# A change to a kernel

A Trainium2 kernel in raw Bass. Each change is traced through the code before it is run; then its result is given, and at the end why.

## The inputs

From the reference program:

~~~python
kernel_name = 'mk_vit_tower_cls_d2_tok_img768_r4_384d76'
~~~

The reference program's inputs, by name, type and shape:

~~~text
x: float32 [4, 3, 512, 192]
cls_tok: float32 [1, 1, 192]
L0_tok_freq_bands: float32 [6]
L0_tok_W: float32 [192, 6912]
L0_attn_norm1_w: float32 [192]
L0_attn_w_in: float32 [192, 780]
L0_attn_conv_w: float32 [384, 4]
L0_attn_w_bc: float32 [384, 96]
L0_attn_D_skip: float32 [6]
L0_attn_w_out: float32 [384, 192]
L0_attn_norm2_w: float32 [192]
L0_attn_ff_w1: float32 [192, 768]
L0_attn_ff_b1: float32 [768]
L0_attn_ff_w2: float32 [768, 192]
L0_attn_ff_b2: float32 [192]
L0_ffn_ln1_g: float32 [192]
L0_ffn_ln1_b: float32 [192]
L0_ffn_in_proj_w: float32 [576, 192]
L0_ffn_in_proj_b: float32 [576]
L0_ffn_out_proj_w: float32 [192, 192]
L0_ffn_out_proj_b: float32 [192]
L0_ffn_ln2_g: float32 [192]
L0_ffn_ln2_b: float32 [192]
L0_ffn_router_w: float32 [8, 192]
L0_ffn_router_b: float32 [8]
L0_ffn_w1: float32 [8, 192, 768]
L0_ffn_b1: float32 [8, 768]
L0_ffn_w2: float32 [8, 768, 192]
L0_ffn_b2: float32 [8, 192]
L1_attn_W: float32 [4, 192, 192]
L1_attn_b: float32 [4, 192]
L1_attn_bn_gamma: float32 [4, 192]
L1_attn_bn_beta: float32 [4, 192]
L1_attn_bn_mean: float32 [4, 192]
L1_attn_bn_var: float32 [4, 192]
L1_ffn_gumbel_weights: float32 [3]
L1_ffn_n1l_g: float32 [192]
L1_ffn_n1l_b: float32 [192]
L1_ffn_n1s_g: float32 [192]
L1_ffn_n1s_b: float32 [192]
L1_ffn_w_qkv: float32 [192, 576]
L1_ffn_w_proj: float32 [192, 192]
L1_ffn_b_proj: float32 [192]
L1_ffn_n2l_g: float32 [192]
L1_ffn_n2l_b: float32 [192]
L1_ffn_n2s_g: float32 [192]
L1_ffn_n2s_b: float32 [192]
L1_ffn_w_fc1: float32 [192, 768]
L1_ffn_b_fc1: float32 [768]
L1_ffn_w_fc2: float32 [768, 192]
L1_ffn_b_fc2: float32 [192]
~~~

## The kernel

This version passes the check below. Parts that the changes do not touch are left out, as marked.

~~~python
from contextlib import ExitStack
import numpy as np
import concourse.bass as bass
from concourse import mybir
ALU = mybir.AluOpType
ACT = mybir.ActivationFunctionType
F32 = mybir.dt.float32
F16 = mybir.dt.float16
I32 = mybir.dt.int32
X = mybir.AxisListType.X
BATCH, SEQ, D = 4, 512, 192
T = SEQ + 1
NT = BATCH * T
TT = 114
NTILE = NT // TT
CW = 3 * TT
NCH = NT // CW
DH = D // 2
NW = SEQ * 3 * D * BATCH // (BATCH * SEQ)
NB2 = 12
HEADS, HD = 12, 16
FF = 4 * D
NF = FF // 128
EXPERTS = 8
DIN, SH, ST, SP = 384, 6, 8, 64
L = 57
# ... lines 27 to 33 stand in the diff
HALF_PI = 1.5707963
CONST = {}
def _constants():
    p = np.arange(128)
# ... lines 38 to 50 left out
    at, cols = 0, []
# ... lines 52 to 59 left out
        self.eng, self.sem, self.n = eng, sem, 0
# ... lines 61 to 67 left out
class Core:
    def __init__(self, nc, ins):
        self.nc, self.ins, self.sems = nc, ins, []
        self.stored = nc.alloc_semaphore("out_stored")
        self.pair = [nc.alloc_psum_tensor(f"banks{2 * i}{2 * i + 1}", [128, 1024], F32) for i in range(4)]
        self.bank = [self.pair[i // 2][:, i % 2 * 512:(i % 2 + 1) * 512] for i in range(8)]
    def sem(self, name):
        self.sems.append(self.nc.alloc_semaphore(name))
        return self.sems[-1]
# ... lines 77 to 81 left out
    def sb(self, ctx, name, shape, dt=F32):
        return ctx.enter_context(self.nc.sbuf_tensor(name, shape, dt))
    def const(self, name, rows=128):
        at, n = CONST[name]
# ... lines 86 to 92 left out
def layer_buffers(c, ctx):
    c.xN = c.sb(ctx, "xN", [128, NTILE, D])
    c.xT = c.sb(ctx, "xT", [128, 2, NT])
# ... lines 96 to 100 left out
def tok_features(c):
# ... lines 102 to 105 left out
    NTOK, HALF, TILES = BATCH * SEQ, BATCH * SEQ // 2, BATCH * SEQ // 256
    steps = [(hf, k, f) for hf in range(2) for k in range(NCC) for f in range(6 if k < NCC - 1 else 3)]
# ... lines 108 to 110 left out
    for n, (hf, k, f) in enumerate(steps[:per]):
# ... lines 112 to 114 left out
    at = per - 5
# ... lines 116 to 125 left out
    def jobs_at(n):
        return [i for i, j in enumerate(jobs) if j[0] == n]
    order = [j[1:] for j in jobs]
    with ExitStack() as ctx:
        wT = c.sb(ctx, "tok_wT", [128, 2, NCC, NB2, D], F16)
# ... lines 131 to 134 left out
        fm = c.sb(ctx, "turns", [128, 2, HALF], I32)
# ... lines 136 to 145 left out
        turns, vown = c.sem("angle_turns"), c.sem("angle_own")
# ... lines 147 to 171 left out
        with nc.Block() as block:
            @block.sync
            def _(sp):
# ... lines 175 to 192 left out
                for hf in range(2):
                    sp.wait_ge(h_v, 2 * (hf + 1))
                    sp.wait_ge(h_s, 2 * (hf + 1))
# ... lines 196 to 198 left out
                sp.wait_ge(cls_in, 16 * BATCH)
                sp.wait_ge(h_in, 16 * (len(seg[0]) + len(seg[1])))
            @block.tensor
            def _(pe):
                idn, idw = c.const("ident"), c.const("ident", DH)[:, 0:DH]
                def turn(i):
                    kind, a, k = order[i]
                    if i >= 4:
                        evicted(pe, i - 4)
                    bank = c.bank[4 + i % 4]
                    if kind == "raw":
                        c0, m = CC[k]
                        if k == 0:
                            pe.wait_ge(raw_in[a % 2], 16 * (a // 2 + 1))
                        for i in range(4):
                            src = raw[:, a % 2, i, c0:c0 + m]
                            ins = pe.transpose(bank[0:m, i * 128:(i + 1) * 128], src, idn)
                            if m < 128:
                                ins = pe.matmul(bank[m:2 * m, i * 128:(i + 1) * 128], src, idn, start=True, stop=True)
                    else:
                        m, f = CC[a][1], k
                        if f == 0:
                            pe.wait_ge(w_in[a % 2], 16 * (a // 2 + 1))
                        for q in range(2):
                            for o in range(2):
                                dst = slice((q * 2 + o) * DH, (q * 2 + o + 1) * DH)
                                if m == 128:
                                    s = 6 * q + f
                                    ins = pe.transpose(bank[:, dst], w[:, a % 2, o, s:s + 127 * NB2 + 1:NB2], idw)
                                else:
                                    s = 6 * q + 2 * f
                                    pe.transpose(bank[0:m, dst], w[:, a % 2, o, s:s + (m - 1) * NB2 + 1:NB2], idw)
                                    s += 1
                                    ins = pe.matmul(bank[m:2 * m, dst], w[:, a % 2, o, s:s + (m - 1) * NB2 + 1:NB2],
                                                    idw, start=True, stop=True)
                    ins.then_inc(tp, 1)
# ... lines 235 to 258 left out
            def _(dve):
                own = Own(dve, vown)
                def turns_of(n):
                    hf, k, f = steps[n]
                    if f == 0:
                        last = max(order.index(("raw", 2 * hf + b, k)) for b in range(2))
                        evicted(dve, last)
                    dve.tensor_scalar(fm[:, n % 2, :], rT[:, k, hf * HALF:(hf + 1) * HALF], freq_col(k, f), None,
                                      ALU.mult).then_inc(turns, 1)
                def rest_of(n):
                    hf, k, f = steps[n]
                    dve.wait_ge(turns, n + 1)
# ... lines 271 to 291 left out
                def write_h(hf):
                    dve.wait_ge(fused, (hf + 1) * per)
                    if hf:
# ... lines 295 to 322 left out
            def _(act):
                def load_w(k):
                    cols = slice(CC[k][0] * NB2, (CC[k][0] + CC[k][1]) * NB2)
# ... lines 326 to 328 left out
                def copy_out(i):
# ... lines 330 to 332 left out
                    if kind == "raw":
                        act.copy(rT[:, k, a * SEQ:(a + 1) * SEQ], bank[:, :]).then_inc(raw_out, 1)
# ... lines 335 to 339 left out
                def write_h(hf):
                    act.wait_ge(fused, (hf + 1) * per)
                    if hf:
# ... lines 343 to 351 left out
                for n in range(N):
# ... lines 353 to 362 left out
                    act.copy(fh[:, s, :, 0, :], feat[:, s, :, :]).then_inc(fhigh, 1)
# ... lines 364 to 369 left out
                for n, (t, p, tile, r, m) in enumerate(seg[1]):
# ... lines 371 to 382 left out
    for i in range(NTILE):
        own.did(dve.bn_aggr(mv[0:TT, i, :], st[0:TT, i, :]))
    own.wait()
class Split:
# ... lines 387 to 393 stand in the diff
    nc = c.nc
    with ExitStack() as ctx:
        st = c.sb(ctx, name + "_st", [128, NTILE, 6])
        mv = c.sb(ctx, name + "_mv", [128, NTILE, 2])
# ... lines 398 to 409 left out
        both = bool(outer and kind)
        sc = c.sb(ctx, name + "_sc", [128, 2, NTILE])
        shift_ready, x_ready = c.sem(name + "_shift"), c.sem(name + "_x_ready")
        if split:
            spans = [[(0, 0, 128)], [(0, 128, 64), (64, 128, 64)]]
        else:
            spans = [[(0, 0, DH)], [(0, DH, DH)]]
# ... lines 417 to 422 stand in the diff
            def _(sp):
                for i, g in enumerate((gains or []) + (biases or [])):
                    at = i if i < halves else 2 + i - halves
# ... lines 426 to 431 left out
            def copy_out(eng, par):
                if n_dma:
                    eng.wait_ge(gb_in, 16 * n_dma)
                for n in range(2 * NCH):
                    if n % 2 != par:
                        continue
                    ch, o = divmod(n, 2)
                    if split and par == 0 and ch:
# ... lines 440 to 442 left out
                    dst, ps = out[0:rows, o, ch * CW:(ch + 1) * CW], c.bank[n % 8][0:rows, 0:CW]
                    g, b = gb[0:rows, half, o:o + 1], gb[0:rows, 2 + half, o:o + 1]
                    if par == 0:
                        if not gains:
                            ins = eng.tensor_copy(dst, ps)
                        elif biases:
                            ins = eng.tensor_scalar(dst, ps, g, b, ALU.mult, ALU.add)
                        else:
                            ins = eng.tensor_scalar(dst, ps, g, None, ALU.mult)
                    else:
                        if not gains:
                            ins = eng.activation(dst, ps, ACT.Copy)
                        elif biases:
                            ins = eng.activation(dst, ps, ACT.Identity, bias=b, scale=g)
                        else:
                            ins = eng.activation(dst, ps, ACT.Copy, scale=g)
                    ins.then_inc(ev[par], 1)
                    if split and par == 1:
                        eng.wait_ge(ev[0], ch + 1)
                        eng.wait_ge(ev[1], ch + 1)
                        cols = slice(ch * CW, (ch + 1) * CW)
                        eng.copy(split.h[:, 0:2, cols], split.x[:, :, cols]).then_inc(high, 1)
            def low_part(eng, ch, o):
                eng.wait_ge(high, ch + 1)
                cols, r = slice(ch * CW, (ch + 1) * CW), (128, 64)[o]
                eng.tensor_tensor(split.h[0:r, 2 + o, cols], split.x[0:r, o, cols], split.h[0:r, o, cols],
                                  ALU.subtract).then_inc(low[o], 1)
# ... lines 470 to 475 stand in the diff
            def _(dve):
                own = Own(dve, own_s)
                done = 0
# ... lines 479 to 496 left out
                elif outer:
# ... lines 498 to 529 left out
                if split:
# ... lines 531 to 543 left out
            def _(pe):
                for n in range(2 * NCH):
                    ch, o = divmod(n, 2)
# ... lines 547 to 555 left out
def mixer(c):
    with ExitStack() as ctx:
        sg = c.sb(ctx, "gate_silu", [128, 3, NT])
        vT = c.sb(ctx, "u_T", [128, 3, NT])
# ... lines 560 to 566 left out
        with ExitStack() as inner:
            mixer_responses(c, inner, coef, gs, ab, zx, de, vT, raw)
        acT = c.sb(ctx, "C_start_T", [96, NT])
        place = [c.xT[:, o, :].bitcast(F16) for o in range(2)]
        half = Halves()
        half.b = place[0][0:112, 0:NT]
        half.ch = place[0][0:112, NT:2 * NT]
        half.cl = place[1][0:48, 0:NT]
        half.spare = place[1][0:48, NT:2 * NT]
        half.wh = c.sb(ctx, "B_end_high", [128, NBC * 96], F16)
        half.wl = c.sb(ctx, "B_end_low", [L, NBC * 96], F16)
# ... lines 578 to 585 left out
def to_tokens(c, name, loads, terms, row, into=None, spike=None):
# ... lines 587 to 590 left out
    with nc.Block() as block:
        @block.sync
        def _(sp):
            for dst, src in loads:
                sp.dma_start(dst, src).then_inc(w_in, 16)
# ... lines 596 to 623 left out
def mixer_project(c, sg, vT, coef):
# ... lines 625 to 627 left out
    with ExitStack() as ctx:
# ... lines 629 to 640 left out
        with nc.Block() as block:
# ... lines 642 to 693 left out
            def _(dve):
# ... lines 695 to 702 left out
                def convolve(m, b):
                    o = vT[:, m, b * T:(b + 1) * T]
                    dve.wait_ge(ev[0], 3 * (m * BATCH + b + 1))
# ... lines 706 to 744 left out
def mixer_responses(c, ctx, coef, gs, ab, zx, de, vT, raw):
    nc = c.nc
    W = L + 2
    g = c.sb(ctx, "G", [128, 2, L, W])
# ... lines 749 to 766 left out
    with nc.Block() as block:
# ... lines 768 to 813 left out
        def _(act):
            for n, (q, t0) in enumerate(jobs):
# ... lines 816 to 820 left out
                if i is not None:
                    act.wait_ge(done, i + 1)
                    act.copy(raw[0:L, bc_range(i)], c.bank[6 + i % 2][0:L, 0:per[i] * 96]).then_inc(moved, 1)
# ... lines 824 to 866 left out
def mixer_bc(c, ctx, raw, gs, ab, zx, acT, half):
# ... lines 868 to 882 left out
    with nc.Block() as block:
# ... lines 884 to 913 left out
        def _(act):
# ... lines 915 to 918 left out
            for n in range(len(jobs)):
                kind, cols, ps = job(n)
                if n == len(jobs) - 1:
                    act.wait_ge(bwd, 2)
                    act.copy(half.wh[0:L, :], bwf).then_inc(bwh, 1)
                    act.copy(half.wh[64:64 + L, :], bwf).then_inc(bwh, 1)
                act.wait_ge(tp, n + 1)
                if kind == 0:
                    act.copy(half.b[0:48, cols], ps[0:48]).then_inc(high, 1)
                elif kind == 1:
                    act.copy(half.ch[0:48, cols], ps[0:48]).then_inc(high, 1)
                    act.copy(half.ch[64:112, cols], ps[0:48]).then_inc(high, 1)
                else:
                    act.copy(acT[:, cols], ps[0:96]).then_inc(acd, 1)
        @block.vector
        def _(dve):
# ... lines 935 to 952 left out
            def low_part(n):
                kind, cols, ps = job(n)
                dve.wait_ge(high, n - 4 if kind == 0 else 5 + 2 * (n - 9))
                if kind == 0:
                    dst, hi = half.b[64:112, cols], half.b[0:48, cols]
                else:
                    dst, hi = half.cl[:, cols], half.ch[0:48, cols]
                dve.tensor_tensor(dst, ps[0:48], hi, ALU.subtract).then_inc(low, 1)
# ... lines 961 to 970 left out
def mixer_chain(c, ctx, sg, vT, gs, acT, half, de):
# ... lines 972 to 991 left out
    N = NBC
    steps = [(ch, b, b * NC1 + ch) for ch in range(NC1) for b in range(BATCH)]
    last = N - BATCH
    with nc.Block() as block:
# ... lines 996 to 1003 left out
        def _(pool):
            pool.memset(u[32:64, :, :], 0.0).then_inc(init, 1)
            pool.memset(wh[32:64, :, :, :], 0.0).then_inc(init, 1)
            pool.memset(mask[32:64, :], 0.0).then_inc(init, 1)
            pool.wait_ge(init, 3)
            pool.tensor_copy(mask[0:48, :], c.const("h48", 48)).then_inc(init, 1)
            pool.wait_ge(init, 4)
            pool.tensor_copy(mask[64:112, :], c.const("h48", 48)).then_inc(init, 1)
            pool.wait_ge(init, 5)
# ... lines 1013 to 1036 left out
        def _(act):
            act.wait_ge(init, 2)
            act.wait_ge(a3_set, 1)
            for n in range(N):
                act.wait_ge(u_t, n + 1)
                if n >= 2:
                    act.wait_ge(y_done, n - 1)
                    act.wait_ge(s_done, min(n - 1, last))
                act.copy(u[0:L, n % 2, :], c.bank[n % 2][0:L, 0:DIN]).then_inc(u_high, 1)
                bc_ = steps[n][2]
                for k in range(3):
                    r = slice(32 * k, 32 * k + 32)
                    act.copy(a3[r, n % 2, k, :], acT[r, bc_ * L:(bc_ + 1) * L]).then_inc(ac_ready, 1)
                act.wait_ge(wt_ready, n + 1)
                for r in (0, LOW):
                    act.copy(wh[r:r + L, n % 2, :, :], wt[:, n % 2, :, :]).then_inc(wt_high, 1)
        @block.tensor
        def _(pe):
# ... lines 1055 to 1071 left out
            for n, (ch, b, bc_) in enumerate(steps):
# ... lines 1073 to 1077 left out
                if ch:
                    pe.wait_ge(s_ready, n - BATCH + 1)
# ... lines 1080 to 1112 left out
        def _(dve):
# ... lines 1114 to 1136 left out
            for n, (ch, b, bc_) in enumerate(steps):
                if n + 1 < N:
                    prepare(n + 1)
                if n < last:
                    dve.wait_ge(s_done, n + 1)
                    if ch >= 2:
                        dve.wait_ge(y_done, n - BATCH + 1)
# ... lines 1144 to 1155 left out
def mlps(c, name, x, variants, func):
    nc = c.nc
    with ExitStack() as ctx:
# ... lines 1159 to 1165 left out
        hh = c.sb(ctx, name + "_hidden_halves", [128, 2, 2, NF, CW], F16)
# ... lines 1167 to 1180 left out
        with nc.Block() as block:
# ... lines 1182 to 1199 left out
            def split_weights(v, hi_eng, scale, lo_eng):
# ... lines 1201 to 1205 left out
                if hi_eng is not None:
                    if v >= 2:
                        hi_eng.wait_ge(down, 3 * (final[v - 2] + 1))
                    for dst, src, loaded, per in highs:
                        hi_eng.wait_ge(loaded, per * (v + 1))
                        scale(dst, src).then_inc(w_high, 1)
# ... lines 1212 to 1233 left out
            def _(pe):
# ... lines 1235 to 1249 left out
                for n, (va, v, ch) in enumerate(jobs):
# ... lines 1251 to 1254 left out
                    for i in range(3):
# ... lines 1256 to 1259 left out
                        t = slice(i * TT, (i + 1) * TT)
                        for f in range(NF):
                            def high_products():
                                return pe.matmul(ps, hh[:, n % 2, 0, f, t], w2[:, s, f, :, 0:cols],
# ... lines 1264 to 1266 left out
                            pe.matmul(ps[:, 0, :], hh[:, n % 2, 1, f, t], w2[:, s, f, 0, 0:cols],
# ... lines 1268 to 1272 left out
            def _(act):
                split_weights(0, act, lambda dst, src: act.activation(dst, src, ACT.Copy, scale=W_SCALE), None)
                for n, (va, v, ch) in enumerate(jobs):
# ... lines 1276 to 1280 left out
                    for f in range(NF):
# ... lines 1282 to 1285 left out
                        if f % 2:
                            act.wait_ge(act_done, m + 1)
                            act.copy(hh[:, n % 2, 0, f - 1:f + 1, :], hid[:, n % 2, f - 1:f + 1, :]).then_inc(high, 1)
            @block.vector
            def _(dve):
                own = Own(dve, own_s)
                split_weights(0, None, None, dve)
                def low_parts(n):
                    for f in range(0, NF, 2):
# ... lines 1295 to 1297 left out
                        dve.tensor_tensor(hh[:, n % 2, 1, f:f + 2, :], hid[:, n % 2, f:f + 2, :],
                                          hh[:, n % 2, 0, f:f + 2, :], ALU.subtract).then_inc(low, 1)
                low_parts(0)
                for n, (va, v, ch) in enumerate(jobs):
# ... lines 1302 to 1323 left out
def qkv(c, name, source, bias, q2, kT, v):
    nc = c.nc
    E2 = 64
    with ExitStack() as ctx:
        w = c.sb(ctx, name + "_w", [DH + 1, 2, 3 * D])
        wrow = c.sb(ctx, name + "_rows", [DH, 6, D]) if bias is not None else None
        parts = c.sb(ctx, name + "_parts", [128, 2, 2, HEADS, E2], F16)
        idh = c.sb(ctx, name + "_ident", [128, 128], F16)
        names = ("_w_in", "_b_in", "_set", "_w_turned", "_placed", "_proj", "_proj_v", "_high", "_low", "_again",
                 "_turned", "_k_out", "_q_out", "_v_out")
        (w_in, b_in, init, wt, placed, pqk, pv, high, low, again, turned, k_out, q_out, v_out) = (
            c.sem(name + x) for x in names)
        tiles = [(b, k) for b in range(BATCH) for k in range(len(KT))]
        N = len(tiles)
        def cols(n):
            b, k = tiles[n]
            return b * T + KT[k][0], KT[k][1]
        def turned_bank(n, z):
            return c.bank[4 + 2 * z + n % 2].bitcast(F16)
        with nc.Block() as block:
# ... lines 1344 to 1349 left out
                    sp.dma_start(w[DH:DH + 1, 1, :], bias.rearrange("(a n) -> a n", a=1)).then_inc(b_in, 16)
            @block.gpsimd
            def _(pool):
                pool.memset(parts[:, :, 0, :, :], 0.0).then_inc(init, 1)
# ... lines 1354 to 1360 stand in the diff
                    pool.wait_ge(high, n + 1)
                    for z, at in ((0, 33), (1, 16)):
                        pool.tensor_copy(parts[0:m, n % 2, z, :, at:at + HD], parts[0:m, n % 2, z, :, 0:HD]
                                         ).then_inc(again, 1)
            @block.tensor
            def _(pe):
                if bias is not None:
# ... lines 1368 to 1373 left out
                    pe.wait_ge(placed, 6)
                    pe.wait_ge(b_in, 16)
                else:
                    pe.wait_ge(w_in, 16)
                    pe.wait_ge(placed, 1)
                def project(n):
# ... lines 1380 to 1387 left out
                    ins.then_inc(pqk, 1)
                    for o in range(2):
                        r = DH + o
                        ins = pe.matmul(c.bank[2 + n % 2][0:m, 0:D], c.xT[0:r, o, at:at + m], w[0:r, o, 2 * D:3 * D],
# ... lines 1392 to 1398 stand in the diff
                    m = cols(n)[1]
                    pe.wait_ge(low, 2 * n + 2)
# ... lines 1401 to 1407 stand in the diff
                                               parts[0:m, n % 2, z, 2 * g:2 * g + 2, :].rearrange("p h e -> p (h e)"),
                                               idh[0:m, 0:m])
                        ins.then_inc(turned, 1)
            def turned_view(n, z, p0, p1):
                m = cols(n)[1]
# ... lines 1413 to 1419 stand in the diff
                        at, m = cols(n)
                        act.wait_ge(pqk, n + 1)
                        if n >= 2:
                            act.wait_ge(turned, 2 * (n - 1))
                        act.copy(parts[0:m, n % 2, :, :, 0:HD],
                                 c.bank[n % 2][0:m, 0:2 * D].rearrange("p (z h e) -> p z h e", z=2, e=HD)
                                 ).then_inc(high, 1)
                        act.wait_ge(pv, n + 1)
                        act.copy(v[0:m, b, k, :, 0:HD], c.bank[2 + n % 2][0:m, 0:D].rearrange("p (h e) -> p h e", e=HD)
                                 ).then_inc(v_out, 1)
# ... lines 1430 to 1438 stand in the diff
                    dve.memset(w[DH:DH + 1, 1, :], 0.0).then_inc(placed, 1)
                else:
                    for a in range(6):
# ... lines 1442 to 1448 stand in the diff
                        dve.wait_ge(high, n + 1)
                        ps = c.bank[n % 2][0:m, 0:2 * D].rearrange("p (z h e) -> p z h e", z=2, e=HD)
                        for z, to in ((0, 16), (1, 33)):
                            dve.tensor_tensor(parts[0:m, n % 2, z, :, to:to + HD], ps[:, z, :, :],
                                              parts[0:m, n % 2, z, :, 0:HD], ALU.subtract).then_inc(low, 1)
                    if n:
# ... lines 1455 to 1555 stand in the diff
                    half, k, _ = B_UNITS[i]
                    kn = KT[k][1]
                    pe.wait_ge(expd, n + 2)
                    if k == 0 and n:
                        pe.wait_ge(copied, 2 * g + half)
                    for hh in range(4):
                        h = 4 * j + hh
                        ins = pe.matmul(acc[32 * hh:32 * hh + 32, 0:HALF], v[0:kn, b, k, h, :],
# ... lines 1564 to 1606 stand in the diff
                    b, j = groups[n // 2]
                    act.wait_ge(summed, NK * (n + 1))
                    if n % 2:
                        act.wait_ge(copied, n)
# ... lines 1611 to 1617 stand in the diff
                    kn = KT[k][1]
                    act.wait_ge(keyed, 2 * n + 2)
                    if n >= 4:
                        act.wait_ge(summed, (n - 4) // 2 + 1)
# ... lines 1622 to 1632 stand in the diff
    i = c.ins
    mlps(c, "ff0", x, [dict(w1=i["L0_attn_ff_w1"], b1=i["L0_attn_ff_b1"], w2=i["L0_attn_ff_w2"], b2=i["L0_attn_ff_b2"],
                            terms=ALL_TERMS, n=D, gain=None, chunks=range(NCH))],
         ACT.Gelu_apprx_tanh)
def attention_layer(c, name, w_qkv, b_qkv, project):
# ... lines 1638 to 1644 stand in the diff
            attention(c, name, q2, kT, v, aT)
        project(ctx, aT)
def heads_out(c, name, aT, weights):
    nc = c.nc
    with ExitStack() as ctx:
        r = c.sb(ctx, name + "_recip", [128, 2, HEADS])
# ... lines 1651 to 1653 left out
        ones, tokens, recips, divided, turned, channels, done, added = (c.sem(name + q) for q in names)
        with nc.Block() as block:
# ... lines 1656 to 1659 left out
            def _(pe):
                for n in range(NTILE + 2):
# ... lines 1662 to 1669 left out
                    if 0 <= i < NTILE:
# ... lines 1671 to 1676 left out
                        ins.then_inc(turned, 1)
# ... lines 1678 to 1690 left out
            def _(act):
                for i in range(NTILE):
                    act.wait_ge(turned, i + 1)
                    if i >= 2:
                        act.wait_ge(done, i - 1)
                    act.copy(oT[0:DH, i % 2, :, :], c.bank[3 + i % 2][0:DH, 0:2 * TT].rearrange("p (k t) -> p k t", k=2)
                             ).then_inc(channels, 1)
            @block.vector
            def _(dve):
# ... lines 1700 to 1703 left out
                for i in range(NTILE):
# ... lines 1705 to 1708 left out
                    if i >= 2:
                        dve.wait_ge(turned, i - 1)
                    dve.tensor_tensor(o[0:TT, i % 2, :].rearrange("p (h e) -> p h e", e=HD), ps[:, :, 0:HD],
                                      r[0:TT, i % 2, :].unsqueeze(2).broadcast_to((TT, HEADS, HD)), ALU.mult
# ... lines 1713 to 1717 left out
def out_proj0(c, ctx, aT):
# ... lines 1719 to 1721 left out
    w_in, b_in, tp, placed = (c.sem("outp_w" + x) for x in ("_in", "_bias_in", "_turned", "_placed"))
    with nc.Block() as block:
# ... lines 1724 to 1731 left out
        def _(dve):
            for o in range(2):
                dve.wait_ge(tp, o + 1)
                dve.tensor_copy(w[0:DH, o, :], c.bank[o][0:DH, 0:D]).then_inc(placed, 1)
# ... lines 1736 to 1744 left out
def route(c, x, comb):
    nc = c.nc
    E = EXPERTS
    with ExitStack() as ctx:
# ... lines 1749 to 1757 left out
        w_in, tp, placed, done = c.sem("router_in"), c.sem("router_turned"), c.sem("router_placed"), c.sem("logits")
        own_s, shifted, exped = c.sem("route_own"), c.sem("logits_shifted"), c.sem("router_exp")
        chunk, biased = c.sem("logits_chunk"), c.sem("logits_biased")
        with nc.Block() as block:
# ... lines 1762 to 1766 left out
            def _(pe):
# ... lines 1768 to 1772 left out
                pe.wait_ge(placed, 2)
# ... lines 1774 to 1793 left out
            def _(dve):
                own = Own(dve, own_s)
                def wide(ap):
# ... lines 1797 to 1807 left out
                for o, k in ((0, 128), (1, 64)):
                    dve.tensor_copy(w[0:k, o, :], c.bank[1][0:k, o * E:(o + 1) * E]).then_inc(placed, 1)
# ... lines 1810 to 1813 left out
                dve.tensor_tensor(L_, L_, wide(m1), ALU.subtract).then_inc(shifted, 1)
# ... lines 1815 to 1845 left out
def spiking(c):
    nc = c.nc
    NK, S3 = len(KT), T // 3
    with ExitStack() as ctx:
# ... lines 1850 to 1855 left out
        with ExitStack() as early:
# ... lines 1857 to 1861 left out
            scaled, tp, placed = c.sem("sp_scaled"), c.sem("sp_turned"), c.sem("sp_placed")
            with nc.Block() as block:
# ... lines 1864 to 1881 left out
                def _(dve):
# ... lines 1883 to 1902 left out
                    for n in range(8):
                        w, o = divmod(n, 2)
                        dve.wait_ge(tp, n + 1)
                        dve.tensor_copy(wT[0:DH, w, o, :], c.bank[n][0:DH, 0:D]).then_inc(placed, 1)
# ... lines 1907 to 1921 left out
        with nc.Block() as block:
            @block.tensor
            def _(pe):
                for n, (kind, a, b, k) in enumerate(jobs):
# ... lines 1926 to 1928 left out
                    if kind == "kv":
                        k0, kn = KT[k]
# ... lines 1931 to 1955 left out
            def _(dve):
                for n, (kind, a, b, k) in enumerate(jobs):
                    dve.wait_ge(done, n + 1)
                    bank = c.bank[n % 8]
                    if kind == "kv":
                        kn = KT[k][1]
# ... lines 1962 to 1998 left out
    half = NTILE // 2
# ... lines 2000 to 2008 left out
    mlps(c, "last", x, variants, ACT.Gelu)
def write_out(c, out):
    nc = c.nc
    summed, stored = c.sem("out_summed"), c.stored
    with nc.Block() as block:
        @block.vector
        def _(dve):
            for k in range(3):
                s = slice(6 * k, 6 * k + 6)
                dve.tensor_tensor(c.hN[0:TT, s, :], c.hN[0:TT, s, :], c.xN[0:TT, s, :], ALU.add).then_inc(summed, 1)
        @block.sync
        def _(sp):
            view = out.rearrange("b t d -> (b t) d").rearrange("(i p) d -> p i d", p=TT)
            for k in range(3):
                s = slice(6 * k, 6 * k + 6)
                sp.wait_ge(summed, k + 1)
# ... lines 2025 to 2083 left out
    arrays, ins = {}, {}
# ... lines 2085 to 2087 left out
        ins[name] = nc.dram_tensor(f"in_{name}_dram", a.shape, _mybir.dt.from_np(a.dtype), kind="ExternalInput").ap()
# ... lines 2089 to 2092 left out
~~~

## The check

Each version is built for the chip and then run in the instruction-level simulator with its race detector on. The run must end, and the outputs must be finite and agree with the reference within bounds. A version can fail by a data race, a semaphore race, a deadlock, NaN or inf, wrong values, a read of memory that it has not written, or a refusal by the build. The simulator fills memory that was never written with NaN and refuses most reads of bytes that still belong to an earlier tile. The race detector takes semaphore waits and drains, with what follows from them, as order. Queue order serves between TensorE's matmuls and transposes, except in the row-tile case below; on another engine it does not order a compute instruction's write after an earlier compute instruction's read, whatever the distance. It also counts as data races, when nothing orders them, two engines on one PSUM bank and 32-partition quadrant, reads included; two matmuls from different row tiles of one tiling mode into one bank and quadrant; and two Pool instructions in which different Q7 cores both read or both write the same 16 partitions, the cores being counted from each operand's start partition. A wait on an engine's compute instruction covers its earlier compute instructions. Most reads of SBUF or PSUM bytes last written under another tensor's name are refused, padding included.

## Change 1, to the kernel above

~~~diff
--- before.py
+++ after.py
@@ -27,7 +27,7 @@
 NC1 = T // L
 NBC = NT // L
 LANES = NBC * SH // 2
-KT = [(k * TT, min(TT, T - k * TT)) for k in range((T + TT - 1) // TT)]
+KT = [(k * 104, min(104, T - k * 104)) for k in range(5)]
 W_SCALE = 64.0
 MAGIC = 12582912.0
 TWO_PI = 6.283185
@@ -387,7 +387,7 @@
     def __init__(self, c, ctx, name):
         self.x = c.sb(ctx, name + "_x", [128, 2, NT])
         self.h = c.sb(ctx, name + "_halves", [128, 4, NT], F16)
-ALL_TERMS = [(0, 0, 128), (1, 1, 128), (2, 0, 128), (0, 2, 128), (1, 3, 64)]
+ALL_TERMS = [(0, 0, 128), (1, 1, 128), (2, 0, 128), (0, 2, 128), (1, 3, 128)]
 def first_terms(rows):
     return [(0, 0, rows), (2, 0, rows), (0, 2, rows)]
 def norm(c, name, outer, kind, gains, biases=None, residual=False, split=None):
@@ -417,6 +417,7 @@
         n_dma *= sum(map(len, spans))
         rows = 128 if split else DH
         high, low = c.sem(name + "_high"), [c.sem(name + "_low_v"), c.sem(name + "_low_p")]
+        rest_zeroed = c.sem(name + "_rest_zeroed")
         out = split.x if split else c.xT
         with nc.Block() as block:
             @block.sync
@@ -470,6 +471,7 @@
             @block.gpsimd
             def _(pool):
                 if split:
+                    pool.memset(split.h[64:128, 3, :], 0.0).then_inc(rest_zeroed, 1)
                     for ch in range(NCH):
                         low_part(pool, ch, 1)
             @block.vector
@@ -1354,7 +1356,8 @@
                 pool.memset(parts[:, :, 1, :, :], 0.0).then_inc(init, 1)
                 pool.tensor_copy(idh[:, :], c.const("ident")).then_inc(init, 1)
                 pool.memset(v[:, :, :, :, HD:2 * HD], 1.0).then_inc(init, 1)
-                pool.wait_ge(init, 4)
+                pool.memset(q2[:, :, NT:], 0.0).then_inc(init, 1)
+                pool.wait_ge(init, 5)
                 pool.memset(parts[:, :, 1, :, 32:33], -1.0).then_inc(init, 1)
                 for n in range(N):
                     m = cols(n)[1]
@@ -1392,7 +1395,7 @@
                                         start=(o == 0), stop=(o == 1))
                     ins.then_inc(pv, 1)
                 project(0)
-                pe.wait_ge(init, 5)
+                pe.wait_ge(init, 6)
                 for n in range(N):
                     if n + 1 < N:
                         project(n + 1)
@@ -1401,7 +1404,7 @@
                     pe.wait_ge(again, 2 * n + 2)
                     if n >= 2:
                         pe.wait_ge(k_out, n - 1)
-                        pe.wait_ge(q_out, 2 * (n - 1))
+                        pe.wait_ge(q_out, n - 1)
                     for z in range(2):
                         for g in range(HEADS // 2):
                             ins = pe.transpose(turned_bank(n, z)[:, g * TT:g * TT + m],
@@ -1413,7 +1416,7 @@
                 return turned_bank(n, z)[p0:p1, 0:6 * TT].rearrange("p (g t) -> p g t", g=6)[:, :, 0:m]
             @block.scalar
             def _(act):
-                act.wait_ge(init, 5)
+                act.wait_ge(init, 6)
                 for n in range(N + 1):
                     if n < N:
                         b, k = tiles[n]
@@ -1430,9 +1433,7 @@
                     if n:
                         at, m = cols(n - 1)
                         act.wait_ge(turned, 2 * n - 1)
-                        for e in range(2):
-                            act.copy(q2[64 * e:64 * e + 64, :, e, at:at + m], turned_view(n - 1, 0, 64 * e, 64 * e + 64)
-                                     ).then_inc(q_out, 1)
+                        act.copy(q2[:, :, at:at + m], turned_view(n - 1, 0, 0, 128)).then_inc(q_out, 1)
             @block.vector
             def _(dve):
                 if bias is None:
@@ -1442,7 +1443,7 @@
                         dve.wait_ge(wt, a + 1)
                         dve.tensor_copy(w[0:DH, :, a * DH:(a + 1) * DH],
                                         c.bank[a][0:DH, 0:D].rearrange("p (o n) -> p o n", o=2)).then_inc(placed, 1)
-                dve.wait_ge(init, 5)
+                dve.wait_ge(init, 6)
                 for n in range(N + 1):
                     if n < N:
                         at, m = cols(n)
@@ -1455,101 +1456,126 @@
                         at, m = cols(n - 1)
                         dve.wait_ge(turned, 2 * n)
                         dve.tensor_copy(kT[:, :, at:at + m], turned_view(n - 1, 1, 0, 128)).then_inc(k_out, 1)
-                    if n < HEADS:
-                        g, e = divmod(n, 2)
-                        dve.memset(q2[64 - 64 * e:128 - 64 * e, g, e, :].bitcast(F32), 0.0)
 def attention(c, name, q2, kT, v, aT):
     nc = c.nc
     NK = len(KT)
     HALF = T // 2 + 1
     START = (0, T - HALF)
+    ROW = 512
+    QT = KT[0][1]
     scale = HD ** -0.5
     groups = [(b, j) for b in range(BATCH) for j in range(3)]
     G = len(groups)
     with ExitStack() as ctx:
-        mx = c.sb(ctx, name + "_max", [128, 2, 2, 4, NK])
+        mx = c.sb(ctx, name + "_max", [128, 2, 4, NK])
         mexp = c.sb(ctx, name + "_max_placed", [128, 2, 2, NK, 128], F16)
         p = c.sb(ctx, name + "_p", [128, 4, 2, HALF])
         idh = c.sb(ctx, name + "_ident", [128, 128], F16)
-        names = ("_set", "_scored", "_maxed", "_placed", "_m_turned", "_m_copied_s", "_m_copied_v", "_keyed", "_exp", "_summed",
-                 "_sums_copied")
-        (init, scored, maxed, placed, mt, mc_s, mc_v, keyed, expd, summed, copied) = (
+        last = c.sb(ctx, name + "_last_keys", [128, HEADS // 2, BATCH, 2], F16)
+        names = ("_set", "_scored", "_last_scored", "_maxed", "_placed", "_m_turned", "_m_copied_s", "_m_copied_v", "_keyed",
+                 "_exp", "_summed", "_sums_copied")
+        (init, scored, lasts, maxed, placed, mt, mc_s, mc_v, keyed, expd, summed, copied) = (
             c.sem(name + x) for x in names)
-        NS, LAG = 40, 6
-        S_UNITS = [(hh, k, half) for hh in range(4) for k in range(NK) for half in range(2)]
-        ring = []
-        for g in range(G + 1):
-            scores_ = [("s", g, i) for i in range(NS)] if g < G else []
-            turns = [("m", g - 1, gi) for gi in range(2)] if g else []
-            ring += scores_[:LAG] + turns + scores_[LAG:]
-        place = {unit: at for at, unit in enumerate(ring)}
+        S_UNITS = [(gi, k, e) for gi in range(2) for k in range(NK) for e in range(2)]
+        NS = len(S_UNITS)
+        PAIRS = NS // 2
         B_UNITS = [(half, k, gi) for half in range(2) for k in range(NK) for gi in range(2)]
         NB = len(B_UNITS)
-        START_RING = place[("m", 0, 1)] + 1
-        EARLY = 9
-        def ring_upto(n):
-            at = START_RING + (n + 1) * (NS + 2) // NB + min(EARLY, (n + 1) * EARLY // NB)
-            return min(len(ring), at)
-        def turn_of(unit):
-            return next(n for n in range(G * NB) if ring_upto(n) > place[unit])
+        LEAD = PAIRS + 3
         mc = (mc_s, mc_v)
         acc = c.bank[3]
+        ring = []
+        for n in range(G * PAIRS + 2):
+            g, u = divmod(n, PAIRS)
+            ring += [("s", 2 * n), ("s", 2 * n + 1)] if g < G else []
+            ring += [("last", g)] if u == PAIRS - 1 else []
+            ring += [("max", g - 1, 0), ("max", g - 1, 1)] if u == 1 and g else []
+        place = {unit: at for at, unit in enumerate(ring)}
+        def bank_of(unit):
+            return c.bank[place[unit] % 3]
         def copy_max(eng, copy, g, gi):
             b, j = groups[g]
             eng.wait_ge(mt, 2 * g + gi + 1)
-            bank = c.bank[place[("m", g, gi)] % 3].bitcast(F16)
+            bank = bank_of(("max", g, gi)).bitcast(F16)
             for e in range(2):
                 r = 64 * e + 32
-                copy(q2[r:r + 1, 2 * j + gi, e, b * T:(b + 1) * T], bank[r:r + 1, 0:T]).then_inc(mc[gi], 1)
+                copy(q2[r:r + 1, 2 * j + gi, b * T:(b + 1) * T], bank[r:r + 1, 0:T]).then_inc(mc[gi], 1)
         with nc.Block() as block:
             @block.gpsimd
             def _(pool):
                 pool.tensor_copy(idh[:, :], c.const("ident")).then_inc(init, 1)
                 pool.memset(mexp[:, :, :, :, :], 0.0).then_inc(init, 1)
-                pool.memset(mx[:, :, :, :, :], 0.0).then_inc(init, 1)
+                pool.memset(mx[:, :, :, :], 0.0).then_inc(init, 1)
+                pool.memset(last[:, :, :, :], 0.0).then_inc(init, 1)
+                pool.wait_ge(init, 4)
+                for e in range(2):
+                    r = slice(64 * e, 64 * e + 64)
+                    pool.tensor_copy(last[r, :, :, e], kT[r, :, ROW:NT:T]).then_inc(init, 1)
             @block.tensor
             def _(pe):
-                pe.wait_ge(init, 3)
-                def ring_unit(at):
-                    kind, g, i = ring[at]
+                pe.wait_ge(init, 6)
+                def free(unit):
+                    at = place[unit]
+                    if at < 3:
+                        return
+                    before = ring[at - 3]
+                    if before[0] == "s":
+                        pe.wait_ge(maxed, before[1] + 1)
+                    elif before[0] == "last":
+                        pe.wait_ge(placed, 2 * before[1] + 2)
+                    else:
+                        pe.wait_ge(mc[before[2]], 2 * before[1] + 2)
+                def score_pair(s):
+                    g, u = divmod(s, PAIRS)
+                    if g >= G:
+                        return
                     b, j = groups[g]
-                    bank = c.bank[at % 3]
-                    if at >= 3:
-                        kind0, g0, i0 = ring[at - 3]
-                        if kind0 == "s":
-                            pe.wait_ge(maxed, g0 * NS + i0 + 1)
-                        else:
-                            pe.wait_ge(mc[i0], 2 * g0 + 2)
-                    if kind == "s":
-                        hh, k, half = S_UNITS[i]
+                    for n in (2 * s, 2 * s + 1):
+                        gi, k, e = S_UNITS[n % NS]
                         q0, qn = KT[k]
-                        k0 = START[half]
-                        pe.matmul(bank[0:qn, 0:HALF],
-                                  q2[:, 2 * j + hh // 2, hh % 2, b * T + q0:b * T + q0 + qn],
-                                  kT[:, 2 * j + hh // 2, b * T + k0:b * T + k0 + HALF],
-                                  start=True, stop=True).then_inc(scored, 1)
-                    else:
-                        pe.wait_ge(placed, 2 * g + 2)
+                        r = slice(64 * e, 64 * e + 64)
+                        free(("s", n))
+                        pe.matmul(bank_of(("s", n))[0:qn, 0:ROW], q2[r, 2 * j + gi, b * T + q0:b * T + q0 + qn],
+                                  kT[r, 2 * j + gi, b * T:b * T + ROW], start=True, stop=True).then_inc(scored, 1)
+                def last_keys(g):
+                    b, j = groups[g]
+                    free(("last", g))
+                    for gi in range(2):
+                        for k in range(NK):
+                            q0, at = b * T + KT[k][0], 2 * (gi * NK + k)
+                            ins = pe.matmul(bank_of(("last", g))[0:QT, at:at + 2], q2[:, 2 * j + gi, q0:q0 + QT],
+                                            last[:, 2 * j + gi, b, :], start=True, stop=True)
+                    ins.then_inc(lasts, 1)
+                def turn(g):
+                    pe.wait_ge(placed, 2 * g + 2)
+                    for gi in range(2):
+                        free(("max", g, gi))
+                        bank = bank_of(("max", g, gi)).bitcast(F16)
                         for k in range(NK):
                             q0, qn = KT[k]
-                            ins = pe.transpose(bank.bitcast(F16)[:, q0:q0 + qn],
-                                               mexp[0:qn, g % 2, i, k, :], idh[0:qn, 0:qn])
+                            ins = pe.transpose(bank[:, q0:q0 + qn], mexp[0:qn, g % 2, gi, k, :], idh[0:qn, 0:qn])
                         ins.then_inc(mt, 1)
-                def keys(n, e):
+                def others(s):
+                    g, u = divmod(s, PAIRS)
+                    if u == PAIRS - 1 and g < G:
+                        last_keys(g)
+                    if u == 1 and 1 <= g <= G:
+                        turn(g - 1)
+                def keys(n):
                     g, i = divmod(n, NB)
                     b, j = groups[g]
                     half, k, gi = B_UNITS[i]
                     k0, kn = KT[k]
-                    if e == 0:
-                        if i == 0:
-                            pe.wait_ge(mc_s, 2 * g + 2)
-                            pe.wait_ge(mc_v, 2 * g + 2)
-                        if n >= 2:
-                            pe.wait_ge(expd, n - 1)
-                    pe.matmul(c.pair[2 + n % 2][0:kn, 512 * e:512 * e + HALF],
-                              kT[:, 2 * j + gi, b * T + k0:b * T + k0 + kn],
-                              q2[:, 2 * j + gi, e, b * T + START[half]:b * T + START[half] + HALF],
-                              start=True, stop=True).then_inc(keyed, 1)
+                    if i < 2:
+                        pe.wait_ge(mc[gi], 2 * g + 2)
+                    if n >= 2:
+                        pe.wait_ge(expd, n - 1)
+                    for e in range(2):
+                        r = slice(64 * e, 64 * e + 64)
+                        pe.matmul(c.pair[2 + n % 2][0:kn, 512 * e:512 * e + HALF],
+                                  kT[r, 2 * j + gi, b * T + k0:b * T + k0 + kn],
+                                  q2[r, 2 * j + gi, b * T + START[half]:b * T + START[half] + HALF],
+                                  start=True, stop=True).then_inc(keyed, 1)
                 def values(n):
                     g, i = divmod(n, NB)
                     b, j = groups[g]
@@ -1564,43 +1590,41 @@
                                         p[0:kn, (n + hh // 2) % 4, hh % 2, :],
                                         start=(k == 0), stop=(k == NK - 1))
                     ins.then_inc(summed, 1)
-                at = 0
-                while at < START_RING:
-                    ring_unit(at)
-                    at += 1
-                for n in range(G * NB + 3):
-                    if n < G * NB:
-                        keys(n, 0)
-                        if at < ring_upto(n):
-                            ring_unit(at)
-                            at += 1
-                        keys(n, 1)
-                    if n >= 3 and n % 2:
-                        values(n - 3)
-                    while at < ring_upto(n):
-                        ring_unit(at)
-                        at += 1
+                for s in range(LEAD):
+                    score_pair(s)
+                    others(s)
+                for t in range(G * PAIRS + 1):
+                    if t < G * PAIRS:
+                        keys(2 * t)
+                        score_pair(LEAD + t)
+                        keys(2 * t + 1)
+                    if t:
+                        values(2 * t - 2)
+                    others(LEAD + t)
             @block.vector
             def _(dve):
-                dve.wait_ge(init, 3)
-                for at, (kind, g, i) in enumerate(ring):
-                    if kind == "s":
-                        hh, k, half = S_UNITS[i]
+                dve.wait_ge(init, 6)
+                for unit in ring:
+                    if unit[0] == "s":
+                        n = unit[1]
+                        gi, k, e = S_UNITS[n % NS]
                         qn = KT[k][1]
-                        dve.wait_ge(scored, g * NS + i + 1)
-                        dve.reduce_max(mx[0:qn, g % 2, half, hh, k:k + 1], c.bank[at % 3][0:qn, 0:HALF], X
+                        dve.wait_ge(scored, n + 1)
+                        dve.reduce_max(mx[0:qn, n // NS % 2, 2 * gi + e, k:k + 1], bank_of(unit)[0:qn, 0:ROW], X
                                        ).then_inc(maxed, 1)
-                        if i == NS - 1:
-                            dve.wait_ge(maxed, (g + 1) * NS)
-                            if g >= 2:
-                                dve.wait_ge(mt, 2 * (g - 1))
-                            for e in range(2):
-                                a, b_ = (mx[:, g % 2, hf, :, :].rearrange("p (i e) k -> p i e k", e=2)[:, :, e, :]
-                                         for hf in range(2))
-                                dve.tensor_tensor(mexp[:, g % 2, :, :, 64 * e + 32], a, b_, ALU.max
-                                                  ).then_inc(placed, 1)
-                    elif i == 1:
-                        copy_max(dve, dve.tensor_copy, g, 1)
+                    elif unit[0] == "last":
+                        g = unit[1]
+                        dve.wait_ge(maxed, NS * (g + 1))
+                        dve.wait_ge(lasts, g + 1)
+                        if g >= 2:
+                            dve.wait_ge(mt, 2 * (g - 1))
+                        for x in range(2):
+                            a = mx[0:QT, g % 2, :, :].rearrange("p (i e) k -> p i e k", e=2)[:, :, x, :]
+                            b_ = bank_of(unit)[0:QT, 0:4 * NK].rearrange("p (i k e) -> p i k e", k=NK, e=2)[:, :, :, x]
+                            dve.tensor_tensor(mexp[0:QT, g % 2, :, :, 64 * x + 32], a, b_, ALU.max
+                                              ).then_inc(placed, 1)
+                    elif unit[2] == 1:
+                        copy_max(dve, dve.tensor_copy, unit[1], 1)
             @block.scalar
             def _(act):
                 def copy_sums(n):
@@ -1611,7 +1635,6 @@
                     at = b * T + START[n % 2]
                     act.copy(aT[:, j, at:at + HALF], acc[:, 0:HALF]).then_inc(copied, 1)
                 copy_max(act, act.copy, 0, 0)
-                turned_in = {turn_of(("m", g, 0)): g for g in range(1, G)}
                 for n in range(G * NB):
                     g, i = divmod(n, NB)
                     half, k, gi = B_UNITS[i]
@@ -1622,11 +1645,11 @@
                     act.activation(p[0:kn, n % 4, :, :],
                                    c.pair[2 + n % 2][0:kn, :].rearrange("p (e q) -> p e q", e=2)[:, :, 0:HALF],
                                    ACT.Exp, scale=scale).then_inc(expd, 1)
-                    if n in turned_in:
-                        copy_max(act, act.copy, turned_in[n], 0)
-                    if i == 1 and g:
+                    if i == NB - 3 and g + 1 < G:
+                        copy_max(act, act.copy, g + 1, 0)
+                    if i == 2 and g:
                         copy_sums(2 * g - 1)
-                    if i == 11:
+                    if i == 12:
                         copy_sums(2 * g)
                 copy_sums(2 * G - 1)
 def ff0(c, x):
@@ -1638,7 +1661,7 @@
     with ExitStack() as ctx:
         aT = c.sb(ctx, name + "_aT", [128, 3, NT])
         with ExitStack() as inner:
-            q2 = c.sb(inner, name + "_q2", [128, HEADS // 2, 2, NT], F16)
+            q2 = c.sb(inner, name + "_q2", [128, HEADS // 2, NT + 8], F16)
             kT = c.sb(inner, name + "_kT", [128, HEADS // 2, NT], F16)
             v = c.sb(inner, name + "_v", [128, BATCH, len(KT), HEADS, 2 * HD])
             qkv(c, name + "_qkv", w_qkv, b_qkv, q2, kT, v)
~~~

### Trace

1. Hunks in order.
- `KT`: five tiles, starts 0, 104, 208, 312, 416; sizes 104 four times, then min(104, 97) = 97.
- `ALL_TERMS`: the last term has 128 rows instead of 64.
- `norm`: semaphore `rest_zeroed`; Pool zeroes `split.h[64:128, 3, :]`.
- `qkv`: Pool zeroes `q2[:, :, NT:]`; `init` 5 becomes 6; `q_out` counts one per tile; one ScalarE copy fills all 128 rows of `q2`; the DVE memsets of `q2` go.
- `attention`: 64-row score and key matmuls, `last`, `lasts`, a new ring over banks 0-2, a new `mx` shape, a new PE order, and moved ScalarE copies.
- `q2` becomes [128, 6, NT + 8].

2. `KT` covers 416 + 97 = 513 = T. In `turned_view` the stride stays TT = 114 and only `0:m` is read, so the gap is never touched. 6·114·2 = 1368 bytes fit a bank. Transpose starts `g*TT` are even, and so is `k*104`. With m = 97 the Trainium skill's PSUM page says a 2-byte transpose of odd count zeroes the following half-word; that is slot column 97, or column 513 of a max bank, neither of which is read. `spiking` also uses `KT`, but its lines are mostly left out; the printed ones take `k0, kn = KT[k]` generically.

3. Does term (1, 3, 128) read unwritten or wrong rows? Spans for o = 1 are `(0, 128, 64), (64, 128, 64)`, so the last 64 channels stand twice. `low_part(pool, ch, 1)` writes h[0:64, 3]; the new memset writes 64:128. The weight rows are those already used by (1, 1, 128), so zeros add nothing. Nothing waits on `rest_zeroed`; however, the memset precedes the Pool's `low[1]` increments, and the reader stands in a later Block. Pool partitions 64-127 and 0-63 are disjoint, so no two cores share a write group.

4. `qkv` `init`: parts 0, parts 1, idh, v, q2 make 5, then the -1.0 memset makes 6. PE, ScalarE and DVE wait for 6. The memset of columns NT to NT+7 does not meet the tile copies, which end at NT.

5. `q_out`: PE at tile n overwrites bank 4 + n%2 after tile n-2, whose copy is increment n-1; `pe.wait_ge(q_out, n - 1)` matches. For n = 2 it is 1, for n = 19 it is 18. The copy of tile n-1 waits `turned` 2n-1, the z = 0 increment. All 128 rows per head pair come from `parts`, whose columns 49-63 are zeroed. The removed memsets supplied zeros for the other head; the 64-row slices no longer need them.

6. Per-head contraction: rows 64e..64e+63 hold q high, q low, row 32, q high against k high, k high, -1, k low. Row 32 of `q2` is zero until `copy_max`. Product equals the former one.

7. `last`: memset, then `pool.wait_ge(init, 4)`, which all four earlier Pool instructions must meet. The e = 1 copy starts at partition 64, so different cores write what the memset wrote, but the wait orders them. The two copies use disjoint partitions. `ROW:NT:T` gives 512, 1025, 1538, 2051: four columns for BATCH. Output [64, 6, 4] matches `last[r, :, :, e]`. Then `init` is 6, as waited.

8. `last_keys` reads QT = 104 queries even for the last tile. For b = 3 that ends at 1539 + 520 = 2059 = NT + 7, inside NT + 8 and zeroed. For b < 3 it runs 7 columns into group g + 3, written in `qkv`. Those columns' row 32 is changed by `copy_max(g+3)`, whose `mt` wait follows this matmul on PE. Result rows 97-103 go into `mexp` but `turn` transposes `0:qn`. Columns 2(gi·5 + k) + x match the view `(i k e)`. Ten `start=True` matmuls share a bank, but the flag clears bits and not data, and nothing accumulates.

9. `mx[0:QT]` rows 97-103 at k = 4 come from the zero memset; the rest from `reduce_max`. The operand is one PSUM and one SBUF tensor, legal. DVE rewrites `mx[g%2]` for group g+2: is that ordered after its own read for g? PE, in `free` of the third unit after `last`, waits `placed` 2g+2, and later `scored` increments are what DVE waits on. Ordered. `mexp` reuse waits `mt` 2(g-1), covering g-2.

10. Ring banks. Head: units 0, 1, 2 need no wait; unit 3 waits `maxed` 1. Around group 0's end: s18, s19, last, s20, s21, s22, where s22 waits `placed` 2. Then s22, s23, max0, max1, s24, s25: max0 waits for s21, max1 for s22, s25 for `mc[0]`, s26 for `mc[1]`. At the tail: s238, s239, last, max0, max1. PE order in `score_pair` and `others` equals ring order; the last turn falls at s = 121, t = 108.

11. Row tiles: the e = 0 and e = 1 scores are consecutive ring places, thus different banks; a bank returns only after a DVE or ScalarE read that waited for its matmul. Keys place e in its own bank, always the same row tile there, and `expd` n-1 guards reuse. `values` has kn of 104 or 97, full-height, in bank 3 only. Could `scored` be met by the e = 1 increment before e = 0? The skill's TensorE page states that matmuls are monotone in start and end, even packed ones, so counts hold.

12. Deadlock over `copied`. Middle, i = 12 of group g: `copy_sums(2g)` needs `summed` 10g+5, given by pair 10g+4 at PE step t = 10g+5. Exp 20g+12 needs keys at t = 10g+6. `values` of pair 10g+5, in that step, waits `copied` 2g+1 after the keys were issued. Closed. At i = 2 the same holds with `summed` 10g and `copied` 2g. End: `copy_sums(2G - 1)` needs 120 pairs; t = 120 issues pair 119.

13. Deadlock over `mc`. `copy_max(g+1, 0)` follows exp i = 17, whose keys are at t = 10g+8. Its turn is at LEAD + t = 10(g+2)+1, hence the end of t = 10g+8, after pair 10g+7, which needs only exp 20g+15. `last_keys(g+1)` came at t = 10g+6. The first score waiting on `mc[0]` is at t = 10g+9, keys(20g+20) at t = 10g+10. For group 0, ScalarE's first act is the copy, the turn is at s = 11, and s = 12 waits for it. No cycle.

14. Values: 512 keys in one reduce plus the last key give the full maximum. Keys wait `mc[gi]` for i < 2, covering both pairs. `p` slots and `v` rows use kn consistently. Buffers shrink: `q2` from 49248 to 24720 bytes, `last` adds 96.

15. Forecast: a pass. The riskiest new access is the overrunning `q2` read in `last_keys`, closed by `pool.memset(q2[:, :, NT:], 0.0)` and `mexp[0:qn, ...]`. Remaining doubt lies in left-out `spiking` lines under the new `KT` and in how increments from two row tiles on `scored` are judged.

Verdict before the run: it passes the check (chance of passing: 81 in 100).

### Result

The version passed the check. It also gave the right result on a Trainium2 chip.

## Why change 1 passed

A near version failed with a data race:

~~~text
PsumBankConflict: PSUM bank conflict (core 0): PE WRITE(banks45) and the earlier DVE READ(banks45) both use PSUM bank 5, partitions 32-63, and nothing orders them: the earlier instruction is DVE instruction #1466 and engine PE is only synchronized with DVE instructions through #1463.
Prior Instruction I-13572 : DVE TensorCopy out=[dt.float16@att0_q2_set+397996:[[12360, 1], [1, 97]]] in=[dt.float16@banks45_set+67136:[[2048, 1], [1, 97]]]  update:S[att0_m_copied_v]++1
[cut]
~~~

From that version to this one (the hunks that bear on the fault; 3 others are left out):

~~~diff
--- before.py
+++ after.py
@@ -1464,5 +1464,4 @@
     ROW = 512
     QT = KT[0][1]
-    EXTRA, TAIL, MAIN = 272, 288, 272
     scale = HD ** -0.5
     groups = [(b, j) for b in range(BATCH) for j in range(3)]
@@ -1482,19 +1482,23 @@
         B_UNITS = [(half, k, gi) for half in range(2) for k in range(NK) for gi in range(2)]
         NB = len(B_UNITS)
-        LEAD, TURN = PAIRS + 3, PAIRS + 1
+        LEAD = PAIRS + 3
         mc = (mc_s, mc_v)
         acc = c.bank[3]
-        def turned(gi):
-            wide = c.bank[6 + gi].bitcast(F16)[:, 2 * MAIN:2 * MAIN + 4 * QT]
-            tail = c.bank[4 + gi].bitcast(F16)[:, 2 * TAIL:2 * TAIL + KT[-1][1]]
-            return wide, tail
+        ring = []
+        for n in range(G * PAIRS + 2):
+            g, u = divmod(n, PAIRS)
+            ring += [("s", 2 * n), ("s", 2 * n + 1)] if g < G else []
+            ring += [("last", g)] if u == PAIRS - 1 else []
+            ring += [("max", g - 1, 0), ("max", g - 1, 1)] if u == 1 and g else []
+        place = {unit: at for at, unit in enumerate(ring)}
+        def bank_of(unit):
+            return c.bank[place[unit] % 3]
         def copy_max(eng, copy, g, gi):
             b, j = groups[g]
             eng.wait_ge(mt, 2 * g + gi + 1)
-            wide, tail = turned(gi)
+            bank = bank_of(("max", g, gi)).bitcast(F16)
             for e in range(2):
                 r = 64 * e + 32
-                copy(q2[r:r + 1, 2 * j + gi, b * T:b * T + 4 * QT], wide[r:r + 1, :]).then_inc(mc[gi], 1)
-                copy(q2[r:r + 1, 2 * j + gi, b * T + 4 * QT:(b + 1) * T], tail[r:r + 1, :]).then_inc(mc[gi], 1)
+                copy(q2[r:r + 1, 2 * j + gi, b * T:(b + 1) * T], bank[r:r + 1, 0:T]).then_inc(mc[gi], 1)
         with nc.Block() as block:
             @block.gpsimd
@@ -1503,7 +1507,23 @@
                 pool.memset(mexp[:, :, :, :, :], 0.0).then_inc(init, 1)
                 pool.memset(mx[:, :, :, :], 0.0).then_inc(init, 1)
+                pool.memset(last[:, :, :, :], 0.0).then_inc(init, 1)
+                pool.wait_ge(init, 4)
+                for e in range(2):
+                    r = slice(64 * e, 64 * e + 64)
+                    pool.tensor_copy(last[r, :, :, e], kT[r, :, ROW:NT:T]).then_inc(init, 1)
             @block.tensor
             def _(pe):
-                pe.wait_ge(init, 3)
+                pe.wait_ge(init, 6)
+                def free(unit):
+                    at = place[unit]
+                    if at < 3:
+                        return
+                    before = ring[at - 3]
+                    if before[0] == "s":
+                        pe.wait_ge(maxed, before[1] + 1)
+                    elif before[0] == "last":
+                        pe.wait_ge(placed, 2 * before[1] + 2)
+                    else:
+                        pe.wait_ge(mc[before[2]], 2 * before[1] + 2)
                 def score_pair(s):
                     g, u = divmod(s, PAIRS)
@@ -1511,36 +1531,35 @@
                         return
                     b, j = groups[g]
-                    for x in range(2):
-                        n = 2 * s + x
-                        gi, k, e = S_UNITS[2 * u + x]
+                    for n in (2 * s, 2 * s + 1):
+                        gi, k, e = S_UNITS[n % NS]
                         q0, qn = KT[k]
                         r = slice(64 * e, 64 * e + 64)
-                        if n >= 3:
-                            pe.wait_ge(maxed, n - 2)
-                        pe.matmul(c.bank[n % 3][0:qn, 0:ROW], q2[r, 2 * j + gi, b * T + q0:b * T + q0 + qn],
+                        free(("s", n))
+                        pe.matmul(bank_of(("s", n))[0:qn, 0:ROW], q2[r, 2 * j + gi, b * T + q0:b * T + q0 + qn],
                                   kT[r, 2 * j + gi, b * T:b * T + ROW], start=True, stop=True).then_inc(scored, 1)
-                    if u == PAIRS - 2:
-                        if g:
-                            pe.wait_ge(placed, 2 * g)
-                        for gi in range(2):
-                            for k in range(NK):
-                                for e in range(2):
-                                    r, at = slice(64 * e, 64 * e + 64), EXTRA + gi * NK + k
-                                    q0 = b * T + KT[k][0]
-                                    ins = pe.matmul(c.bank[4 + e][0:QT, at:at + 1], q2[r, 2 * j + gi, q0:q0 + QT],
-                                                    kT[r, 2 * j + gi, b * T + ROW:b * T + T], start=True, stop=True)
-                                    if (gi, k) == (1, NK - 1):
-                                        ins.then_inc(lasts, 1)
+                def last_keys(g):
+                    b, j = groups[g]
+                    free(("last", g))
+                    for gi in range(2):
+                        for k in range(NK):
+                            q0, at = b * T + KT[k][0], 2 * (gi * NK + k)
+                            ins = pe.matmul(bank_of(("last", g))[0:QT, at:at + 2], q2[:, 2 * j + gi, q0:q0 + QT],
+                                            last[:, 2 * j + gi, b, :], start=True, stop=True)
+                    ins.then_inc(lasts, 1)
                 def turn(g):
                     pe.wait_ge(placed, 2 * g + 2)
                     for gi in range(2):
-                        if g:
-                            pe.wait_ge(mc[gi], 4 * g)
-                        wide, tail = turned(gi)
+                        free(("max", g, gi))
+                        bank = bank_of(("max", g, gi)).bitcast(F16)
                         for k in range(NK):
                             q0, qn = KT[k]
-                            dst = tail if k == NK - 1 else wide[:, q0:q0 + qn]
-                            ins = pe.transpose(dst, mexp[0:qn, g % 2, gi, k, :], idh[0:qn, 0:qn])
+                            ins = pe.transpose(bank[:, q0:q0 + qn], mexp[0:qn, g % 2, gi, k, :], idh[0:qn, 0:qn])
                         ins.then_inc(mt, 1)
+                def others(s):
+                    g, u = divmod(s, PAIRS)
+                    if u == PAIRS - 1 and g < G:
+                        last_keys(g)
+                    if u == 1 and 1 <= g <= G:
+                        turn(g - 1)
                 def keys(n):
                     g, i = divmod(n, NB)
@@ -1549,5 +1568,5 @@
                     k0, kn = KT[k]
                     if i < 2:
-                        pe.wait_ge(mc[gi], 4 * g + 4)
+                        pe.wait_ge(mc[gi], 2 * g + 2)
                     if n >= 2:
                         pe.wait_ge(expd, n - 1)
@@ -1583,31 +1601,29 @@
                     if t:
                         values(2 * t - 2)
-                    s = LEAD + t - TURN
-                    if s % PAIRS == 0 and s // PAIRS < G:
-                        turn(s // PAIRS)
+                    others(LEAD + t)
             @block.vector
             def _(dve):
-                dve.wait_ge(init, 3)
-                for n in range(G * NS):
-                    g, i = divmod(n, NS)
-                    gi, k, e = S_UNITS[i]
-                    qn = KT[k][1]
-                    dve.wait_ge(scored, n + 1)
-                    dve.reduce_max(mx[0:qn, g % 2, 2 * gi + e, k:k + 1], c.bank[n % 3][0:qn, 0:ROW], X
-                                   ).then_inc(maxed, 1)
-                    if i == NS - 1:
-                        dve.wait_ge(maxed, n + 1)
-                        dve.wait_ge(lasts, 2 * g + 2)
+                dve.wait_ge(init, 6)
+                for unit in ring:
+                    if unit[0] == "s":
+                        n = unit[1]
+                        gi, k, e = S_UNITS[n % NS]
+                        qn = KT[k][1]
+                        dve.wait_ge(scored, n + 1)
+                        dve.reduce_max(mx[0:qn, n // NS % 2, 2 * gi + e, k:k + 1], bank_of(unit)[0:qn, 0:ROW], X
+                                       ).then_inc(maxed, 1)
+                    elif unit[0] == "last":
+                        g = unit[1]
+                        dve.wait_ge(maxed, NS * (g + 1))
+                        dve.wait_ge(lasts, g + 1)
                         if g >= 2:
                             dve.wait_ge(mt, 2 * (g - 1))
                         for x in range(2):
                             a = mx[0:QT, g % 2, :, :].rearrange("p (i e) k -> p i e k", e=2)[:, :, x, :]
-                            last = c.bank[4 + x][0:QT, EXTRA:EXTRA + 2 * NK].rearrange("p (i k) -> p i k", k=NK)
-                            dve.tensor_tensor(mexp[0:QT, g % 2, :, :, 64 * x + 32], a, last, ALU.max
+                            b_ = bank_of(unit)[0:QT, 0:4 * NK].rearrange("p (i k e) -> p i k e", k=NK, e=2)[:, :, :, x]
+                            dve.tensor_tensor(mexp[0:QT, g % 2, :, :, 64 * x + 32], a, b_, ALU.max
                                               ).then_inc(placed, 1)
-                        if g == G - 1:
-                            copy_max(dve, dve.tensor_copy, g, 1)
-                    if g and i == 3:
-                        copy_max(dve, dve.tensor_copy, g - 1, 1)
+                    elif unit[2] == 1:
+                        copy_max(dve, dve.tensor_copy, unit[1], 1)
             @block.scalar
             def _(act):
~~~

The place most easily broken is the PSUM home of the turned row maxima. In the near version `turned(gi)` put the last 97 columns in `c.bank[4 + gi]`, which the key products also use.

The message's DVE read decodes to group 0, gi = 1, e = 0. The `q2` offset 397996 is 32·12360 + 2060 + 416, and the bank offset 67136 is 32·2048 + 1024 + 2·288. That is the tail copy out of bank 5. The PE writer's line is cut; it is likely `keys(0)`, e = 1. At i = 0 that unit has gi = 0, so it waits only `pe.wait_ge(mc[gi], 4 * g + 4)` on ScalarE's copies. PE's last DVE wait before it, `maxed` 23 for score 25, fits #1463; then reduce 23, the wide copy and the tail copy #1466.

Here `bank_of(("max", g, gi))` lies in banks 0 to 2, while keys write `c.pair[2 + n % 2]`, banks 4 to 7. A ring bank is rewritten only after `free`, which after a max unit runs `pe.wait_ge(mc[before[2]], 2 * before[1] + 2)`. So `i < 2` in `keys` has only `q2`'s rows 32 and 96 to guard, separately for each gi.

The rule, one PSUM bank and 32-partition quadrant for one engine at a time unless ordered, comes from the message and from the Trainium skill's PSUM page.

The trace in hindsight. The forecast was right. 

Step 10 decided it: s25 waits `mc[0]`, s26 waits `mc[1]`, so both max banks are released by their copies. Step 1 puts the ring in banks 0-2; that the keys write banks 4 to 7, apart from it, is in the code but in no step. Step 15 names another place, the overrunning `q2` read, as riskiest; the near run points to the max banks instead.

Step 2 on `spiking` and step 3 on the weight rows of (1, 3, 128) rested on left-out lines. The pass settles both for this kernel in the simulator, and the detector's acceptance of `scored` increments from two row tiles. The chip run gave the right result too.

To carry over. When a change moves intermediate results into a PSUM bank, list every later writer of that bank and check that waits or drains, with what follows from them, order it after the engine that reads those results; a wait on the partner engine's copy of the other half does not cover it, unless the partner had itself waited for that reader.
